# A change to a kernel

A Trainium2 kernel in raw Bass. Each change is traced through the code before it is run; then its result is given, and at the end why.

## The inputs

From the reference program:

~~~python
kernel_name = 'mk_hybrid_d2_jaxref_r8_a6b881'
~~~

The reference program's inputs, by name, type and shape:

~~~text
L0_attn_a_x: float32 [2, 1024, 128]
L0_attn_a_Wq: float32 [128, 128]
L0_attn_a_bq: float32 [128]
L0_attn_a_Wk: float32 [128, 128]
L0_attn_a_bk: float32 [128]
L0_attn_a_Wv: float32 [128, 128]
L0_attn_a_bv: float32 [128]
L0_attn_a_Wo: float32 [128, 128]
L0_attn_a_bo: float32 [128]
L0_attn_b_wqk: float32 [128, 128]
L0_attn_b_wov: float32 [128, 128]
L0_ffn_gate_w: float32 [8, 128]
L0_ffn_w1: float32 [8, 128, 128]
L0_ffn_b1: float32 [8, 128]
L0_ffn_w2: float32 [8, 128, 128]
L0_ffn_b2: float32 [8, 128]
L0_ffn_w3: float32 [8, 128, 128]
L0_ffn_b3: float32 [8, 128]
L0_ffn_sw1: float32 [256, 128]
L0_ffn_sw2: float32 [256, 128]
L0_ffn_sw3: float32 [128, 256]
L1_attn_a_Wq: float32 [128, 128]
L1_attn_a_bq: float32 [128]
L1_attn_a_Wk: float32 [128, 128]
L1_attn_a_bk: float32 [128]
L1_attn_a_Wv: float32 [128, 128]
L1_attn_a_bv: float32 [128]
L1_attn_a_Wo: float32 [128, 128]
L1_attn_a_bo: float32 [128]
L1_attn_a_pos_emb: float32 [1, 8, 125]
L1_attn_b_qA: float32 [4, 4, 4]
L1_attn_b_qS: float32 [4, 32, 32]
L1_attn_b_qb: float32 [128]
L1_attn_b_kA: float32 [4, 4, 4]
L1_attn_b_kS: float32 [4, 32, 32]
L1_attn_b_kb: float32 [128]
L1_attn_b_vA: float32 [4, 4, 4]
L1_attn_b_vS: float32 [4, 32, 32]
L1_attn_b_vb: float32 [128]
L1_attn_b_oA: float32 [4, 4, 4]
L1_attn_b_oS: float32 [4, 32, 32]
L1_attn_b_ob: float32 [128]
L1_attn_b_g1: float32 [128]
L1_attn_b_b1: float32 [128]
L1_attn_b_g2: float32 [128]
L1_attn_b_b2: float32 [128]
L1_ffn_Wqkv: float32 [6, 128, 3072]
L1_ffn_q_scale: float32 [6, 64]
L1_ffn_k_scale: float32 [6, 64]
L1_ffn_Wo: float32 [6, 1024, 128]
L1_ffn_ln_g: float32 [6, 128]
L1_ffn_ln_b: float32 [6, 128]
L1_ffn_W1: float32 [6, 128, 682]
L1_ffn_b1: float32 [6, 682]
L1_ffn_W2: float32 [6, 341, 128]
L1_ffn_b2: float32 [6, 128]
~~~

## The kernel

This version passes the check below. Parts that the changes do not touch are left out, as marked.

~~~python
from contextlib import ExitStack
import numpy as np
import concourse.bass as bass
from concourse import mybir
F32 = mybir.dt.float32
BF16 = mybir.dt.bfloat16
ALU = mybir.AluOpType
ACT = mybir.ActivationFunctionType
AX = mybir.AxisListType.X
P = 128
B, L, D = 2, 1024, 128
NT = B * L // P
TB = L // P
NG = NT // 4
EPS = 1e-5
NEG = -3.0e38
FAR = -1.0e25
A_WIN, A_H, A_DH = 64, 16, 8
E_N, I_SH = 8, 256
H, DH = 16, 8
DEPTH, LH, LD, LW = 6, 16, 64, 32
INNER = LH * LD
HID = int(D * 4 * 2 / 3)
HCH = [128, 128, HID - 256]
HALF = LD // 2
def over(ap, axis, shape):
    return ap.unsqueeze(axis).to_broadcast(shape)
class Chain:
    def __init__(self, engine, sem):
        self.engine, self.sem, self.n = engine, sem, 0
    def step(self, instruction):
        self.n += 1
        instruction.then_inc(self.sem, 1)
    def wait(self):
        self.engine.wait_ge(self.sem, self.n)
def build(nc, t, out):
    ctx = ExitStack()
    with ctx:
        te, ve, ac, gp, sp = nc.tensor, nc.vector, nc.scalar, nc.gpsimd, nc.sync
        every = []
        def signals(names):
            made = [ctx.enter_context(nc.semaphore(n)) for n in names.split()]
            every.extend(made)
            return made
# ... lines 45 to 48 left out
        V, G = Chain(ve, dve_own), Chain(gp, pool_own)
        PS = ctx.enter_context(nc.psum_tensor("PS", [P, 8, 512], F32))
        def flat(a, b):
            return PS[:, a:b, :].rearrange("p a b -> p (a b)")
        X = sb("X", P, NT, D)
        ident = sb("ident", P, P)
# ... lines 55 to 71 left out
        def load(*pairs):
            for dst, src in pairs:
                sp.dma_start(dst, src).then_inc(loaded, 16)
            sp.wait_ge(loaded, 16 * len(pairs))
# ... lines 76 to 88 left out
        def norm_root(g):
            gp.wait_ge(var_out, g + 1)
            gp.tensor_tensor(rstd[:, g % 2, :], rstd[:, g % 2, :], minus_half[:, 0:4], ALU.pow).then_inc(rstd_out)
        def norm_apply(g, src, xn, turned=True, affine=None):
# ... lines 93 to 128 left out
        qk_mm, v_mm, sc_mm, p_turn, pv_mm, o_turn, o_mm = signals("a_qk_mm a_v_mm a_sc_mm a_p_turn a_pv_mm a_o_turn a_o_mm")
        kT_out, qT_out, exp_out, pT_out, oT_out = signals("a_kT_out a_qT_out a_exp_out a_pT_out a_oT_out")
        km_out, vc_out, sub_out, o_out, add_out, bias_out = signals(
            "a_km_out a_vc_out a_sub_out a_o_out a_add_out a_bias_out")
        def window_attention():
            with ExitStack() as own:
                def sl(name, *shape):
                    return own.enter_context(nc.sbuf_tensor("a_" + name, list(shape), F32))
                W_K, VR = A_WIN + P, 4
                wq, wk, wv, wo = (sl(n, P, D) for n in ("wq", "wk", "wv", "wo"))
# ... lines 139 to 144 left out
                vc = sl("vc", P, VR, 2, A_H, A_DH + 1)
# ... lines 146 to 150 left out
                G.wait()
# ... lines 152 to 155 left out
                sp.wait_ge(loaded, 16 * 11)
                fence()
                def xw(i, a, b):
# ... lines 159 to 174 stand in the diff
                        te.matmul(PS[:, 0, P:P + W_K], wk[:, :], xw(i, 0, W_K), start=True, stop=True).then_inc(qk_mm)
                    def scores(i, k):
                        par = i % 2
                        te.wait_ge(qT_out, i + 1)
# ... lines 179 to 181 left out
                        for c in range(2):
                            for g in (2 * k, 2 * k + 1):
                                rows = slice(32 * g, 32 * g + 32)
                                m = te.matmul(PS[A_WIN * c:A_WIN * (c + 1), 4 + g, :], qT[rows, par, A_WIN * c:A_WIN * (c + 1)],
                                              kTm[rows, par, :, A_WIN * c:A_WIN * c + P], start=True, stop=True)
                        m.then_inc(sc_mm)
                    def turn(i, n):
# ... lines 189 to 217 stand in the diff
                    te.wait_ge(xT_out, NG)
# ... lines 219 to 244 stand in the diff
                        if i >= 1:
                            ac.wait_ge(km_out, i)
                        ac.activation(kT[:, :], PS[:, 0, P:P + W_K], ACT.Identity, bias=bk[:, 0:1]).then_inc(kT_out)
                        if i >= 2:
                            ac.wait_ge(sc_mm, 2 * (i - 1))
                        ac.activation(qT[:, i % 2, :], PS[:, 0, 0:P], ACT.Identity, bias=bq[:, 0:1]).then_inc(qT_out)
                    def exponent(i, k):
                        sh = S[:, i % 2, 8 * k:8 * k + 8, :]
                        ac.wait_ge(sub_out, 2 * i + k + 1)
                        ac.activation(sh, sh, ACT.Exp, scale=float(A_DH) ** -0.5).then_inc(exp_out)
                    def turned(i, n):
                        ac.wait_ge(p_turn, 4 * i + n + 1)
                        if i >= 2:
                            ac.wait_ge(pv_mm, i - 1)
                        ac.copy(pT[:, i % 2, 4 * n:4 * n + 4, :].rearrange("p a b -> p (a b)"), PS[:, 2 + n % 2, :]).then_inc(pT_out)
                    for g in range(NG):
# ... lines 261 to 287 stand in the diff
                        banks = PS[:, 4 + 2 * k:6 + 2 * k, :].rearrange("p b (h k) -> p (b h) k", k=P)
                        m8 = mx[:, 8 * k:8 * k + 8]
                        ve.wait_ge(sc_mm, 2 * i + k + 1)
                        if i % TB == 0:
                            V.step(ve.tensor_scalar(banks[0:A_WIN, :, 0:A_WIN], banks[0:A_WIN, :, 0:A_WIN], NEG, None, ALU.add))
                            V.wait()
                        V.step(ve.tensor_reduce(m8, banks, AX, ALU.max))
                        V.wait()
                        if i >= 2:
# ... lines 297 to 303 stand in the diff
                        if i >= 1:
                            ve.wait_ge(o_turn, i)
                        ve.tensor_tensor(o[:, :].rearrange("p (h d) -> p h d", h=A_H), got[:, :, 0:A_DH],
                                         over(rs[:, :], 2, [P, A_H, A_DH]), ALU.mult).then_inc(o_out)
                    def residual(i):
                        ve.wait_ge(o_mm, i + 1)
                        ve.wait_ge(bias_out, 1)
                        ve.tensor_tensor(X[:, i, :], PS[:, 3, 0:D], X[:, i, :], ALU.add).then_inc(add_out)
                    norm_stats(0, X)
                    for g in range(NG):
                        if g < NG - 1:
                            norm_stats(g + 1, X)
# ... lines 316 to 328 stand in the diff
                            values_copy(i + 2)
                def pool():
                    for g in range(NG):
                        norm_root(g)
                    for i in range(NT):
# ... lines 334 to 337 left out
                        gp.tensor_tensor(kTm[:, par, :, :], over(kT[:, :], 1, [P, 4, W_K]),
                                         over(headmask[:, :], 2, [P, 4, W_K]), ALU.mult).then_inc(km_out)
                        if i == 1:
                            gp.wait_ge(xn_out, NG)
                            gp.tensor_tensor(X[:, :, :], X[:, :, :], over(bo[:, :], 1, [P, NT, D]), ALU.add).then_inc(bias_out)
                pe()
                act()
                dve()
# ... lines 346 to 360 stand in the diff
                sw3 = sl("sw3", P, 2, D)
                lower = sl("lower", P, E_N, E_N)
                sc = sl("sc", P, NT, E_N)
                mask = sl("mask", P, NT, E_N)
# ... lines 365 to 376 stand in the diff
                     (sw12[:, :], t["f_sw12T"]), (sw3[:, :, :], t["f_sw3T"].rearrange("(c p) d -> p c d", p=P)),
                     (lower[:, :, :].rearrange("p a b -> p (a b)"), row("f_lower", E_N * E_N)))
                fence()
                def xt(i):
# ... lines 381 to 400 stand in the diff
                        te.matmul(PS[:, 4, :], xt(i), sw12[:, :], start=True, stop=True).then_inc(up_mm)
                    def down(i):
                        for n, bank in ((0, 7), (1, 5)):
                            te.wait_ge(hT_out, 2 * i + n + 1)
                            if i >= 1 and n == 0:
                                te.wait_ge(y_out, 2 * i - 1)
# ... lines 407 to 417 stand in the diff
                        m.then_inc(z_mm)
# ... lines 419 to 439 stand in the diff
                    ac.wait_ge(scores_out, 1)
# ... lines 441 to 466 stand in the diff
                        ve.wait_ge(sc_exp, 1)
                        V.step(ve.tensor_reduce(r1[:, :], sc[:, :, :], AX, ALU.add))
                        V.wait()
                        V.step(ve.reciprocal(r1[:, :], r1[:, :]))
# ... lines 471 to 476 stand in the diff
                        ve.tensor_tensor(gt4, rival, own_s, ALU.is_gt)
                        V.step(ve.tensor_tensor(eq4, rival, own_s, ALU.is_equal))
                        V.wait()
                        V.step(ve.tensor_tensor(eq[:, :, :], eq[:, :, :],
                                                over(lower[:, :, :].rearrange("p a b -> p (a b)"), 1, [P, NT, E_N * E_N]), ALU.mult))
                        V.wait()
                        V.step(ve.tensor_tensor(gt[:, :, :], gt[:, :, :], eq[:, :, :], ALU.add))
# ... lines 484 to 543 stand in the diff
                pool()
                fence()
        q_mm, xv_mm, s_mm, s_turn, out_mm = signals("b_q_mm b_xv_mm b_s_mm b_s_turn b_out_mm")
        exp1_out, pT1_out, QT_out, XV_out, S_out, nmx_out, rs_out, oadd_out = signals(
            "b_exp_out b_pT_out b_QT_out b_XV_out b_S_out b_nmx_out b_rs_out b_add_out")
        def causal_attention():
            with ExitStack() as own:
                def sl(name, *shape):
                    return own.enter_context(nc.sbuf_tensor("b_" + name, list(shape), F32))
# ... lines 553 to 560 left out
                def pe():
                    def scores(i):
                        bank = 2 * (i % 2)
                        if i >= 2:
                            te.wait_ge(S_out, i - 1)
                        for n in range(2):
                            at = A_WIN + (i // TB) * L + n * 512
                            m = te.matmul(PS[:, bank + n, :], QT[:, i * P:(i + 1) * P], XNT[:, at:at + 512], start=True, stop=True)
                        m.then_inc(s_mm)
                    def values(i):
# ... lines 571 to 587 left out
                    for g in range(NG):
# ... lines 589 to 595 left out
                        for j in range(4):
                            at = A_WIN + (4 * g + j) * P
# ... lines 598 to 606 left out
                def act():
                    def exponent(i):
                        par = i % 2
                        ac.wait_ge(nmx_out, i + 1)
                        if i >= 2:
                            ac.wait_ge(rs_out, i - 1)
                        ac.activation(S[:, par, :], S[:, par, :], ACT.Exp, bias=nmx[:, par:par + 1],
                                      accum_out=sm[:, par:par + 1]).then_inc(exp1_out)
# ... lines 615 to 625 left out
                def dve():
                    def scores(i):
# ... lines 628 to 658 left out
                def pool():
                    for g in range(NG):
                        norm_root(g)
# ... lines 662 to 675 left out
                def sl(name, *shape):
                    return own.enter_context(nc.sbuf_tensor("c_" + name, list(shape), F32))
# ... lines 678 to 767 left out
                def pool():
                    for g in range(NG):
                        norm_root(g)
# ... lines 771 to 809 left out
        def linear_attention():
            f, S4 = 4, D // 4
            with ExitStack() as own:
                def sl(name, *shape):
                    return own.enter_context(nc.sbuf_tensor("d_" + name, list(shape), F32))
# ... lines 815 to 904 left out
                def dve_attend():
                    at = np.float32(np.pi / 2) * np.arange(1, B + 1, dtype=np.float32) / np.float32(B)
# ... lines 907 to 961 left out
        sq_out, V_out, r_copy, e_out, wT_out, ov_out, ot_out, ln_out, y0_out = signals(
            "l_sq_out l_V_out l_r_copy l_exp_out l_wT_out l_O_out l_oT_out l_ln_out l_y0_out")
        rq_out, rk_out, ssr_out, ss_out, rn_out, ms_out, rsum_out, y_add = signals(
# ... lines 965 to 970 left out
        NL, FG = NT * DEPTH, NG * DEPTH
        def local_stack(tag):
            with ExitStack() as own:
                def sl(name, *shape, dtype=F32):
                    return own.enter_context(nc.sbuf_tensor(tag + name, list(shape), dtype))
# ... lines 976 to 980 left out
                w2 = sl("w2", P, 2, 3, D)
                b1 = sl("b1", P, 2, 2, 3)
# ... lines 983 to 985 left out
                mask = sl("mask", P, 2, 2 * LW, dtype=BF16)
                ident_b = sl("ident_b", P, P, dtype=BF16)
                sq = sl("sq", P, 2, INNER)
                ssq, y0, itm = (sl(n, P, 2 * LH) for n in ("ssq", "y0", "itm"))
# ... lines 990 to 999 left out
                sm, rs = sl("sm", P, 2 * 8), sl("rs", P, 2 * 8)
                O, oT = sl("O", P, 8, 2, LD), sl("oT", P, 8, P)
# ... lines 1002 to 1014 stand in the diff
                UP = (0, 4, 2)
                def phase(s, k):
                    g, r = divmod(s - k, 4)
                    return g if r == 0 and 0 <= g < FG else None
                def past(s, k):
                    return max(0, min(FG, (s - k) // 4 + 1))
                def at_ge(engine, sem, value):
                    if value > 0:
                        engine.wait_ge(sem, value)
# ... lines 1024 to 1027 left out
                def pe():
# ... lines 1029 to 1032 left out
                    def scores(n):
# ... lines 1034 to 1073 left out
                    def project_v(n):
                        te.wait_ge(rq_out, min(n + 3, NL))
                        for r in range(2):
                            wv = weights(n, 2 * INNER, 3 * INNER).rearrange("p (c r d) -> p r c d", r=2, d=LD)[:, r, :, :]
# ... lines 1078 to 1085 left out
                    def values(n):
# ... lines 1087 to 1112 left out
                    def output(n):
                        te.wait_ge(ot_out, 2 * n + 2)
                        te.wait_ge(ms_out, 2 * min(n + 2, NL))
                        at_ge(te, y_add, n)
                        for c in range(8):
                            m = te.matmul(PS[:, 5, 0:D], oT[:, c, :], wo[:, layer(n) % 2, c, :], start=(c == 0), stop=(c == 7))
                        m.then_inc(out_pr)
# ... lines 1120 to 1124 left out
                    def up(s, g, c):
                        l, n, bank = g // NG, HCH[c], UP[c]
# ... lines 1127 to 1136 left out
                    def down(s, g):
                        te.wait_ge(h_out, 3 * g + 3)
                        te.wait_ge(ms_out, 2 * min(s + 1, NL))
                        for j in range(4):
                            for c, n in enumerate((P, P, HCH[2] + 1)):
                                m = te.matmul(PS[:, 4, j * D:(j + 1) * D], hT[0:n, c, j * P:(j + 1) * P], w2[0:n, g // NG % 2, c, :],
                                              start=(c == 0), stop=(c == 2))
                        m.then_inc(f_down)
# ... lines 1145 to 1150 left out
                    for s in range(-2, 4 * FG + 8):
                        widened, narrowed, turned = phase(s, 6), phase(s, 7), phase(s, 8)
# ... lines 1153 to 1182 left out
                def act():
# ... lines 1184 to 1199 left out
                    def squares(n, c):
                        at_ge(ac, ssr_out, 2 * n + c - 1 if n else 0)
                        for b in range(2):
                            ac.wait_ge((q_pr, k_pr)[c], 2 * n + b + 1)
                            ac.activation(sq[:, c, b * 512:(b + 1) * 512], PS[:, 2 * c + b, :], ACT.Square).then_inc(sq_out)
                    def values_out(n):
                        ac.wait_ge(val_mm, n + 1)
                        at_ge(ac, ot_turn, 2 * n)
                        for r in range(2):
                            ac.copy(O[:, :, r, :], PS[:, 6 + r, :].rearrange("p (c d) -> p c d", d=LD)).then_inc(ov_out)
# ... lines 1210 to 1218 left out
                    def turned(n, c):
                        for b in range(2):
                            ac.wait_ge(r_turn, 4 * n + (0 if c else 2) + b + 1)
                            at_ge(ac, sim_mm, n)
                            if c and n % 2:
                                at_ge(ac, halo_out, (n - 1) // 2)
                            lo = slot(n)
                            dst = kT[:, 4 * b:4 * b + 4, lo:lo + P] if c else qT[:, 4 * b:4 * b + 4, :]
                            ac.copy(dst, PS[:, 2 * c + b, :].rearrange("p (c q) -> p c q", c=4)).then_inc(r_copy)
                    def copy_x(count, g):
# ... lines 1229 to 1233 left out
                        ac.copy(XST[64:, g * 512 + 1:g * 512 + 1 + n], PS[64:, 4, 0:n]).then_inc(XST_out)
# ... lines 1235 to 1240 left out
                    def copy_norm(g):
# ... lines 1242 to 1245 left out
                        ac.activation(xnT[:, :], PS[:, 4, :], ACT.Identity, scale=lng[:, l % 2, :], bias=lnb[:, l % 2, :]).then_inc(nT_out)
                    def gelu(g, c):
                        n, at = HCH[c], 3 * g + c
                        ac.wait_ge(f_up, at + 1)
                        at_ge(ac, h_out, at - 1)
                        ac.activation(gl[0:n, at % 2, :], PS[0:n, UP[c], :], ACT.Gelu, bias=b1[0:n, g // NG % 2, 1, c:c + 1]).then_inc(gelu_out)
                    ac.preload_act_table_set("natural_log_exp_and_others")
                    for g in range(NG):
# ... lines 1254 to 1272 stand in the diff
                        if 1 <= s <= NL:
                            output_turned(s - 1)
                        if widened is not None:
                            copy_norm(widened)
                        if xT is not None and xT < FG - NG:
# ... lines 1278 to 1287 left out
                def dve():
                    def softmax(n):
# ... lines 1290 to 1296 left out
                        ve.tensor_tensor(Pm[:, n % 2, :, 0, :], banks[0], over(mx[:, 0, :], 2, [P, 8, 2 * LW]), ALU.subtract).then_inc(ms_out)
                        V.wait()
                        ve.tensor_tensor(Pm[:, n % 2, :, 1, :], banks[1], over(mx[:, 1, :], 2, [P, 8, 2 * LW]), ALU.subtract).then_inc(ms_out)
                    def rotate(n, c):
# ... lines 1301 to 1307 left out
                        for b in range(2):
                            ve.wait_ge(sq_out, 4 * n + 2 * c + b + 1)
# ... lines 1310 to 1317 left out
                    def sums(n):
                        ve.wait_ge(e_out, 2 * n + 2)
                        V.wait()
                        V.step(ve.tensor_reduce(sm[:, :], Pm[:, n % 2, :, :, :].rearrange("p c r k -> p (c r) k"), AX, ALU.add))
                        V.wait()
# ... lines 1323 to 1335 stand in the diff
                        if l:
                            ve.wait_ge(x_turn, NG * l + i // 4 + 1)
                        else:
                            ve.wait_ge(x_turn, i // 4 + 1)
                        ve.tensor_tensor(Y[:, i, :], PS[:, 5, 0:D], Y[:, i, :], ALU.add).then_inc(y_add)
                    def statistics(g):
                        ve.wait_ge(shifted, 64 * (g // 2 + 1) + 48 * ((g + 1) // 2))
                        V.wait()
# ... lines 1344 to 1347 left out
                        V.wait()
# ... lines 1349 to 1351 left out
                        V.wait()
                        ve.tensor_tensor(fneg[:, :], zero[:, :], fmv[:, :, 0], ALU.subtract)
                        ve.tensor_tensor(frs[:, :], fmv[:, :, 1], eps[:, :], ALU.add).then_inc(fvar_out)
                    def middle(g):
                        ve.wait_ge(froot_out, g + 1)
                        at_ge(ve, xnorm_out, g)
                        ve.tensor_tensor(fmid[:, :], fneg[:, :], frs[:, :], ALU.mult).then_inc(fmid_out)
                    def gate(g, c):
                        n, at = HCH[c], 3 * g + c
                        ve.wait_ge(gelu_out, at + 1)
# ... lines 1362 to 1377 left out
                    for s in range(-2, 4 * FG + 8):
                        widened, narrowed, measured = phase(s, 6), phase(s, 7), phase(s, 5)
# ... lines 1380 to 1575 left out
    scale = ((half + f(0.4 * LD)) / f(1.4 * LD))[None, :] ** power[:, None]
    scale = np.concatenate([scale, scale], -1)
# ... lines 1578 to 1598 left out
        for part in "ASb":
# ... lines 1600 to 1623 left out
~~~

## The check

Each version is built for the chip and then run in the instruction-level simulator with its race detector on. The run must end, and the outputs must be finite and agree with the reference within bounds. A version can fail by a data race, a semaphore race, a deadlock, NaN or inf, wrong values, a read of memory that it has not written, or a refusal by the build. The simulator fills memory that was never written with NaN and refuses most reads of bytes that still belong to an earlier tile.

## Change 1, to the kernel above

~~~diff
--- before.py
+++ after.py
@@ -159,16 +159,16 @@
                     return XNT[:, i * P + a:i * P + b]
                 def pe():
                     def project_v(i):
-                        if i >= 4:
-                            te.wait_ge(o_out, i - 3)
                         if i >= 1:
                             te.wait_ge(vc_out, i)
+                        if i >= 3:
+                            te.wait_ge(pT_out, 4 * (i - 3) + 3)
                         for c in range(2):
-                            m = te.matmul(PS[:, 1, c * P:(c + 1) * P], xw(i, A_WIN * c, A_WIN * c + P), wv[:, :], start=True, stop=True)
+                            m = te.matmul(PS[:, 2, c * P:(c + 1) * P], xw(i, A_WIN * c, A_WIN * c + P), wv[:, :], start=True, stop=True)
                         m.then_inc(v_mm)
                     def project_qk(i):
-                        if i >= 4:
-                            te.wait_ge(oT_out, i - 3)
+                        if i >= 5:
+                            te.wait_ge(oT_out, i - 4)
                         if i >= 1:
                             te.wait_ge(qT_out, i)
                         te.matmul(PS[:, 0, 0:P], wq[:, :], xw(i, A_WIN, W_K), start=True, stop=True)
@@ -189,29 +189,32 @@
                         te.wait_ge(exp_out, 2 * i + n // 2 + 1)
                         if 4 * i + n >= 2:
                             te.wait_ge(pT_out, 4 * i + n - 1)
-                        if i >= 2 and n == 1:
-                            te.wait_ge(add_out, i - 1)
+                        if n == 0:
+                            te.wait_ge(vc_out, min(i + 3, NT))
+                        if i >= 3 and n == 1:
+                            te.wait_ge(add_out, i - 2)
                         for h in range(4):
                             m = te.transpose(PS[:, 2 + n % 2, h * P:(h + 1) * P], S[:, i % 2, 4 * n + h, :], ident[:, :])
                         m.then_inc(p_turn)
-                    def values(i):
-                        te.wait_ge(vc_out, min(i + 4, NT))
-                        te.wait_ge(pT_out, 4 * i + 4)
-                        if i >= 1:
+                    def values(i, n):
+                        te.wait_ge(vc_out, i + 1)
+                        te.wait_ge(pT_out, 4 * i + n + 1)
+                        if i >= 1 and n == 0:
                             te.wait_ge(o_out, i)
-                        for h in range(A_H):
+                        for h in range(4 * n, 4 * n + 4):
                             for c in range(2):
-                                m = te.matmul(PS[A_WIN * c:A_WIN * (c + 1), 1, 2 * P + h * (A_DH + 1):2 * P + (h + 1) * (A_DH + 1)],
+                                m = te.matmul(PS[A_WIN * c:A_WIN * (c + 1), 1, h * (A_DH + 1):(h + 1) * (A_DH + 1)],
                                               pT[:, i % 2, h, A_WIN * c:A_WIN * (c + 1)], vc[:, i % VR, c, h, :],
                                               start=True, stop=True)
-                        m.then_inc(pv_mm)
+                        if n == 3:
+                            m.then_inc(pv_mm)
                     def turn_o(i):
                         te.wait_ge(o_out, i + 1)
-                        te.wait_ge(qT_out, min(i + 4, NT))
+                        te.wait_ge(qT_out, min(i + 5, NT))
                         te.transpose(PS[:, 0, 0:P], o[:, :], ident[:, :]).then_inc(o_turn)
                     def output(i):
                         te.wait_ge(oT_out, i + 1)
-                        te.wait_ge(pT_out, 4 * min(i + 2, NT))
+                        te.wait_ge(pT_out, 4 * min(i + 3, NT))
                         te.matmul(PS[:, 3, 0:D], oT[:, :], wo[:, :], start=True, stop=True).then_inc(o_mm)
                     for g in range(NG):
                         norm_turn(g, xn4[:, g % 2, :, :])
@@ -219,26 +222,36 @@
                     for i in range(2):
                         project_qk(i)
                         project_v(i)
-                    for i in range(NT + 3):
+                    for i in range(NT + 4):
+                        turned, valued, out = 1 <= i <= NT, 2 <= i < NT + 2, 3 <= i < NT + 3
                         if i < NT:
                             scores(i, 0)
-                        if i >= 3:
-                            output(i - 3)
-                        if 2 <= i < NT + 2:
-                            values(i - 2)
-                        if 1 <= i <= NT:
+                        if i >= 4:
+                            output(i - 4)
+                        if turned:
                             turn(i - 1, 0)
+                        if valued:
+                            values(i - 2, 0)
+                        if out:
+                            turn_o(i - 3)
+                        if turned:
                             turn(i - 1, 1)
+                        if valued:
+                            values(i - 2, 1)
                         if i < NT:
                             scores(i, 1)
-                        if 1 <= i <= NT:
+                        if turned:
                             turn(i - 1, 2)
+                        if valued:
+                            values(i - 2, 2)
+                        if i + 2 < NT:
+                            project_qk(i + 2)
+                        if turned:
                             turn(i - 1, 3)
-                        if 2 <= i < NT + 2:
-                            turn_o(i - 2)
+                        if valued:
+                            values(i - 2, 3)
                         if i + 2 < NT:
                             project_v(i + 2)
-                            project_qk(i + 2)
                 def act():
                     def project(i):
                         ac.wait_ge(qk_mm, i + 1)
@@ -261,27 +274,33 @@
                         norm_copy(g, kept_T(g))
                     for i in range(2):
                         project(i)
-                    for i in range(NT + 2):
-                        for k in range(2):
-                            if i < NT:
-                                exponent(i, k)
-                            if 1 <= i <= NT:
-                                turned(i - 1, 2 * k)
-                                turned(i - 1, 2 * k + 1)
-                        if i >= 2:
-                            ac.wait_ge(o_turn, i - 1)
-                            if i >= 3:
-                                ac.wait_ge(o_mm, i - 2)
+                    for i in range(NT + 3):
+                        if 1 <= i <= NT:
+                            turned(i - 1, 0)
+                        if i >= 3:
+                            ac.wait_ge(o_turn, i - 2)
+                            if i >= 4:
+                                ac.wait_ge(o_mm, i - 3)
                             ac.copy(oT[:, :], PS[:, 0, 0:P]).then_inc(oT_out)
+                        if 1 <= i <= NT:
+                            turned(i - 1, 1)
+                        if i < NT:
+                            exponent(i, 0)
+                        if 1 <= i <= NT:
+                            turned(i - 1, 2)
                         if i + 2 < NT:
                             project(i + 2)
+                        if 1 <= i <= NT:
+                            turned(i - 1, 3)
+                        if i < NT:
+                            exponent(i, 1)
                 def dve():
                     def values_copy(i):
                         ve.wait_ge(v_mm, i + 1)
                         if i >= VR:
                             ve.wait_ge(pv_mm, i - VR + 1)
                         for c in range(2):
-                            m = ve.tensor_tensor(vc[:, i % VR, c, :, 0:A_DH], PS[:, 1, c * P:(c + 1) * P].rearrange("p (h d) -> p h d", h=A_H),
+                            m = ve.tensor_tensor(vc[:, i % VR, c, :, 0:A_DH], PS[:, 2, c * P:(c + 1) * P].rearrange("p (h d) -> p h d", h=A_H),
                                                  bv[:, :].rearrange("p (h d) -> p h d", h=A_H), ALU.add)
                         m.then_inc(vc_out)
                     def softmax(i, k):
@@ -297,7 +316,7 @@
                             ve.wait_ge(p_turn, 4 * (i - 1))
                         ve.tensor_tensor(S[:, i % 2, 8 * k:8 * k + 8, :], banks, over(m8, 2, [P, 8, P]), ALU.subtract).then_inc(sub_out)
                     def divide(i):
-                        got = PS[:, 1, 2 * P:2 * P + A_H * (A_DH + 1)].rearrange("p (h d) -> p h d", h=A_H)
+                        got = PS[:, 1, 0:A_H * (A_DH + 1)].rearrange("p (h d) -> p h d", h=A_H)
                         ve.wait_ge(pv_mm, i + 1)
                         V.step(ve.reciprocal(rs[:, :], got[:, :, A_DH]))
                         V.wait()
@@ -316,13 +335,13 @@
                         norm_apply(g, X, xn4[:, g % 2, :, :])
                     for i in range(2):
                         values_copy(i)
-                    for i in range(NT + 3):
+                    for i in range(NT + 4):
+                        if 3 <= i < NT + 3:
+                            divide(i - 3)
                         if i < NT:
                             softmax(i, 0)
-                        if i >= 3:
-                            residual(i - 3)
-                        if 2 <= i < NT + 2:
-                            divide(i - 2)
+                        if i >= 4:
+                            residual(i - 4)
                         if i < NT:
                             softmax(i, 1)
                         if i + 2 < NT:
@@ -346,15 +365,16 @@
                 pool()
                 fence()
         gate_mm, up_mm, h_turn, y_mm, sg_turn, z_mm = signals("f_gate_mm f_up_mm f_h_turn f_y_mm f_sg_turn f_z_mm")
-        sc_exp, silu_out, sgs_out, hT_out, sT_out = signals("f_sc_exp f_silu_out f_sgs_out f_hT_out f_sT_out")
-        gate_out, scores_out, hin_out, x3_out, sg_out, y_out, x3_used, zadd_out, x3m_out = signals(
-            "f_gate_out f_scores_out f_hin_out f_x3_out f_sg_out f_y_out f_x3_used f_zadd_out f_x3m_out")
+        sc_exp, silu_out, sgs_out, hT_out, sT_out, x3_out = signals("f_sc_exp f_silu_out f_sgs_out f_hT_out f_sT_out f_x3_out")
+        gate_out, scores_out, mask_out, hin_out, sg_out, y_out, y3_out, zadd_out = signals(
+            "f_gate_out f_scores_out f_mask_out f_hin_out f_sg_out f_y_out f_y3_out f_zadd_out")
+        x3m_out, tree_out = signals("f_x3m_out f_tree_out")
         def mixture(tag):
             with ExitStack() as own:
                 def sl(name, *shape):
                     return own.enter_context(nc.sbuf_tensor(tag + name, list(shape), F32))
                 gate = sl("gate", P, E_N)
-                w13 = sl("w13", P, E_N, 2, D)
+                w13 = sl("w13", P, 2, E_N, D)
                 w2 = sl("w2", P, E_N, D)
                 b1, b2, b3 = (sl(n, P, E_N, D) for n in ("b1", "b2", "b3"))
                 sw12 = sl("sw12", P, 2 * I_SH)
@@ -365,12 +385,12 @@
                 r1 = sl("r1", P, NT)
                 gt, eq = sl("gt", P, NT, E_N * E_N), sl("eq", P, NT, E_N * E_N)
                 hin, x3 = sl("hin", P, 2, E_N, D), sl("x3", P, 2, E_N, D)
-                hT, y8 = sl("hT", P, E_N, D), sl("y8", P, E_N, D)
-                sg, sT, y1 = sl("sg", P, I_SH), sl("sT", P, I_SH), sl("y1", P, D)
+                hT, y8 = sl("hT", P, E_N, D), sl("y8", P, 2, E_N, D)
+                sg, sT = sl("sg", P, I_SH), sl("sT", P, I_SH)
                 def spread(name):
                     return t[name].rearrange("e d -> (e d)").rearrange("(a n) -> a n", a=1).to_broadcast([P, E_N * D])
-                load((gate[:, :], t["f_gateT"]), (w13[:, :, 0, :], t["f_w1T"].rearrange("e d h -> d e h")),
-                     (w13[:, :, 1, :], t["f_w3T"].rearrange("e d h -> d e h")), (w2[:, :, :], t["f_w2T"].rearrange("e h d -> h e d")),
+                load((gate[:, :], t["f_gateT"]), (w13[:, 0, :, :], t["f_w1T"].rearrange("e d h -> d e h")),
+                     (w13[:, 1, :, :], t["f_w3T"].rearrange("e d h -> d e h")), (w2[:, :, :], t["f_w2T"].rearrange("e h d -> h e d")),
                      (b1[:, :, :].rearrange("p e d -> p (e d)"), spread("f_b1")),
                      (b2[:, :, :].rearrange("p e d -> p (e d)"), spread("f_b2")),
                      (b3[:, :, :].rearrange("p e d -> p (e d)"), spread("f_b3")),
@@ -381,20 +401,22 @@
                     return XNT[:, A_WIN + i * P:A_WIN + (i + 1) * P]
                 def pe():
                     def turn(i):
-                        for n in range(2):
-                            te.wait_ge(silu_out, 4 * i + 2 * n + 2)
-                            if i >= 1 and n == 0:
+                        for n, bank in ((0, 6), (1, 5)):
+                            te.wait_ge(silu_out, 2 * i + n + 1)
+                            if i >= 1 and n == 1:
                                 te.wait_ge(y_out, 2 * i)
                             elif i >= 1:
-                                te.wait_ge(hT_out, 2 * i)
+                                te.wait_ge(hT_out, 2 * i - 1)
                             for e in range(4 * n, 4 * n + 4):
-                                m = te.transpose(PS[:, 5 + n, (e % 4) * P:(e % 4 + 1) * P], hin[:, i % 2, e, :], ident[:, :])
+                                m = te.transpose(PS[:, bank, (e % 4) * P:(e % 4 + 1) * P], hin[:, i % 2, e, :], ident[:, :])
                             m.then_inc(h_turn)
                     def up(i):
                         for n in range(4):
-                            if i >= 1:
-                                te.wait_ge(x3_out, 4 * (i - 1) + n + 1)
-                            te.matmul(PS[:, n, :], xt(i), w13[:, 2 * n:2 * n + 2, :, :].rearrange("p e k h -> p (e k h)"),
+                            if i >= 1 and n < 2:
+                                te.wait_ge(hin_out, 2 * (i - 1) + n + 1)
+                            elif i >= 1:
+                                te.wait_ge(x3_out, 2 * (i - 1) + n - 1)
+                            te.matmul(PS[:, n, :], xt(i), w13[:, n // 2, 4 * (n % 2):4 * (n % 2) + 4, :].rearrange("p e h -> p (e h)"),
                                       start=True, stop=True).then_inc(up_mm)
                         if i >= 1:
                             te.wait_ge(zadd_out, i)
@@ -407,11 +429,12 @@
                             for e in range(4 * n, 4 * n + 4):
                                 m = te.matmul(PS[:, bank, (e % 4) * D:(e % 4 + 1) * D], hT[:, e, :], w2[:, e, :], start=True, stop=True)
                             m.then_inc(y_mm)
-                    def shared(i):
+                    def shared_turn(i):
                         te.wait_ge(sg_out, i + 1)
                         for j in range(2):
                             m = te.transpose(PS[:, 4, j * P:(j + 1) * P], sg[:, j * P:(j + 1) * P], ident[:, :])
                         m.then_inc(sg_turn)
+                    def shared_down(i):
                         te.wait_ge(sT_out, i + 1)
                         for j in range(2):
                             m = te.matmul(PS[:, 4, I_SH:I_SH + D], sT[:, j * P:(j + 1) * P], sw3[:, j, :], start=(j == 0), stop=(j == 1))
@@ -419,21 +442,20 @@
                     for g in range(NG):
                         norm_turn(g, xn4[:, g % 2, :, :])
                         te.wait_ge(xT_out, g + 1)
-                        if g >= 2:
-                            te.wait_ge(gate_out, g - 1)
                         for j in range(4):
-                            m = te.matmul(PS[:, 1 + g % 2, j * E_N:(j + 1) * E_N], xt(4 * g + j), gate[:, :], start=True, stop=True)
+                            m = te.matmul(PS[:, 1 + g, j * E_N:(j + 1) * E_N], xt(4 * g + j), gate[:, :], start=True, stop=True)
                         m.then_inc(gate_mm)
                     te.wait_ge(gate_out, NG)
                     for i in range(NT + 1):
                         if i:
                             turn(i - 1)
+                            shared_down(i - 1)
                         if i < NT:
                             up(i)
                         if i:
                             down(i - 1)
                         if i < NT:
-                            shared(i)
+                            shared_turn(i)
                 def act():
                     for g in range(NG):
                         norm_copy(g, kept_T(g))
@@ -441,26 +463,36 @@
                     ac.activation(sc[:, :, :], sc[:, :, :], ACT.Exp).then_inc(sc_exp)
                     for i in range(NT + 1):
                         if i:
-                            for n in range(2):
+                            for n, bank in ((0, 6), (1, 5)):
                                 ac.wait_ge(h_turn, 2 * (i - 1) + n + 1)
                                 if i >= 2:
-                                    ac.wait_ge(y_mm, 2 * (i - 1))
-                                ac.copy(hT[:, 4 * n:4 * n + 4, :].rearrange("p a b -> p (a b)"), PS[:, 5 + n, :]).then_inc(hT_out)
+                                    ac.wait_ge(y_mm, 2 * (i - 2) + n + 1)
+                                ac.copy(hT[:, 4 * n:4 * n + 4, :].rearrange("p a b -> p (a b)"), PS[:, bank, :]).then_inc(hT_out)
                         if i < NT:
-                            for k in range(4):
-                                h = hin[:, i % 2, 2 * k:2 * k + 2, :]
-                                ac.wait_ge(hin_out, 4 * i + k + 1)
+                            for n in range(2):
+                                h = hin[:, i % 2, 4 * n:4 * n + 4, :]
+                                ac.wait_ge(hin_out, 2 * i + n + 1)
                                 ac.activation(h, h, ACT.Silu).then_inc(silu_out)
                             ac.wait_ge(up_mm, 5 * i + 5)
                             if i >= 1:
                                 ac.wait_ge(sg_turn, i)
                             ac.activation(sg[:, :], PS[:, 4, 0:I_SH], ACT.Silu).then_inc(sgs_out)
+                            if i >= 2:
+                                ac.wait_ge(y3_out, i - 1)
+                            if i == 0:
+                                ac.wait_ge(mask_out, 1)
+                            for n in range(2):
+                                for e in range(4 * n, 4 * n + 4):
+                                    m = ac.activation(x3[:, i % 2, e, :], PS[:, 2 + n, (e % 4) * D:(e % 4 + 1) * D], ACT.Copy, scale=sc[:, i, e:e + 1])
+                                m.then_inc(x3_out)
                             ac.wait_ge(sg_turn, i + 1)
+                            if i >= 1:
+                                ac.wait_ge(z_mm, i)
                             ac.copy(sT[:, :], PS[:, 4, 0:I_SH]).then_inc(sT_out)
                 def dve():
-                    def choose():
-                        all3, four = [P, NT, E_N], [P, NT, E_N, E_N]
-                        ve.wait_ge(gate_out, NG)
+                    all3, four = [P, NT, E_N], [P, NT, E_N, E_N]
+                    def scores():
+                        V.wait()
                         V.step(ve.tensor_reduce(r1[:, :], sc[:, :, :], AX, ALU.max))
                         V.wait()
                         ve.tensor_tensor(sc[:, :, :], sc[:, :, :], over(r1[:, :], 2, all3), ALU.subtract).then_inc(scores_out)
@@ -471,6 +503,7 @@
                         V.wait()
                         V.step(ve.tensor_tensor(sc[:, :, :], sc[:, :, :], over(r1[:, :], 2, all3), ALU.mult))
                         V.wait()
+                    def choose():
                         gt4 = gt[:, :, :].rearrange("p t (a b) -> p t a b", a=E_N)
                         eq4 = eq[:, :, :].rearrange("p t (a b) -> p t a b", a=E_N)
                         rival, own_s = over(sc[:, :, :], 2, four), over(sc[:, :, :], 3, four)
@@ -484,60 +517,69 @@
                         V.wait()
                         V.step(ve.tensor_reduce(mask[:, :, :], gt4, AX, ALU.add))
                         V.wait()
-                        V.step(ve.tensor_scalar(mask[:, :, :], mask[:, :, :], 1.5, None, ALU.is_lt))
-                        V.wait()
+                        ve.tensor_scalar(mask[:, :, :], mask[:, :, :], 1.5, None, ALU.is_lt).then_inc(mask_out)
                     def up(i):
-                        par = i % 2
                         if i >= 2:
                             ve.wait_ge(h_turn, 2 * (i - 1))
-                        for e in range(E_N):
-                            if e % 2 == 0:
-                                ve.wait_ge(up_mm, 5 * i + e // 2 + 1)
-                            at = (e % 2) * 256
-                            m = ve.scalar_tensor_tensor(hin[:, par, e, :], PS[:, e // 2, at:at + D], sc[:, i, e:e + 1], b1[:, e, :],
-                                                        ALU.mult, ALU.add)
-                            x = ve.scalar_tensor_tensor(x3[:, par, e, :], PS[:, e // 2, at + D:at + 2 * D], sc[:, i, e:e + 1], b3[:, e, :],
-                                                        ALU.mult, ALU.add)
-                            if e % 2:
-                                m.then_inc(hin_out)
-                                x.then_inc(x3_out)
+                        for n in range(2):
+                            ve.wait_ge(up_mm, 5 * i + n + 1)
+                            for e in range(4 * n, 4 * n + 4):
+                                m = ve.scalar_tensor_tensor(hin[:, i % 2, e, :], PS[:, n, (e % 4) * D:(e % 4 + 1) * D], sc[:, i, e:e + 1], b1[:, e, :],
+                                                            ALU.mult, ALU.add)
+                            m.then_inc(hin_out)
+                    def gated(i):
                         ve.wait_ge(sgs_out, i + 1)
                         ve.tensor_tensor(sg[:, :], sg[:, :], PS[:, 4, I_SH:], ALU.mult).then_inc(sg_out)
                     def down(i):
+                        y = y8[:, i % 2, :, :]
+                        if i >= 2:
+                            ve.wait_ge(tree_out, i - 1)
                         for n, bank in ((0, 7), (1, 5)):
                             ve.wait_ge(y_mm, 2 * i + n + 1)
-                            ve.tensor_tensor(y8[:, 4 * n:4 * n + 4, :], PS[:, bank, :].rearrange("p (e d) -> p e d", e=4),
+                            ve.tensor_tensor(y[:, 4 * n:4 * n + 4, :], PS[:, bank, :].rearrange("p (e d) -> p e d", e=4),
                                              b2[:, 4 * n:4 * n + 4, :], ALU.add).then_inc(y_out)
                         ve.wait_ge(x3m_out, i + 1)
                         ve.wait_ge(y_out, 2 * i + 2)
-                        ve.tensor_tensor(y8[:, :, :], y8[:, :, :], x3[:, i % 2, :, :], ALU.mult).then_inc(x3_used)
-                        ve.wait_ge(x3_used, i + 1)
-                        V.step(ve.tensor_reduce(y1[:, :], y8[:, :, :].rearrange("p e d -> p d e"), AX, ALU.add))
-                        V.wait()
-                        ve.wait_ge(zadd_out, i + 1)
-                        V.step(ve.tensor_tensor(X[:, i, :], X[:, i, :], y1[:, :], ALU.add))
+                        ve.tensor_tensor(y, y, x3[:, i % 2, :, :], ALU.mult).then_inc(y3_out)
                     norm_stats(0, X)
                     for g in range(NG):
                         if g < NG - 1:
                             norm_stats(g + 1, X)
                         norm_apply(g, X, xn4[:, g % 2, :, :])
+                    for g in range(NG):
                         ve.wait_ge(gate_mm, g + 1)
-                        ve.tensor_copy(sc[:, 4 * g:4 * g + 4, :], PS[:, 1 + g % 2, 0:4 * E_N].rearrange("p (j e) -> p j e", j=4)).then_inc(gate_out)
-                    choose()
+                        ve.tensor_copy(sc[:, 4 * g:4 * g + 4, :], PS[:, 1 + g, 0:4 * E_N].rearrange("p (j e) -> p j e", j=4)).then_inc(gate_out)
+                    ve.wait_ge(gate_out, NG)
+                    scores()
+                    for i in range(NT + 1):
+                        if i:
+                            ve.wait_ge(z_mm, i)
+                            ve.tensor_tensor(X[:, i - 1, :], PS[:, 4, I_SH:I_SH + D], X[:, i - 1, :], ALU.add).then_inc(zadd_out)
+                        if i < NT:
+                            up(i)
+                            gated(i)
+                        if i == 0:
+                            choose()
+                        if i:
+                            down(i - 1)
+                def pool():
+                    for g in range(NG):
+                        norm_root(g)
                     for i in range(NT + 1):
                         if i < NT:
-                            up(i)
+                            x = x3[:, i % 2, :, :]
+                            gp.wait_ge(x3_out, 2 * i + 2)
+                            G.step(gp.tensor_tensor(x, x, b3[:, :, :], ALU.add))
+                            G.wait()
+                            gp.tensor_tensor(x, x, over(mask[:, i, :], 2, [P, E_N, D]), ALU.mult).then_inc(x3m_out)
                         if i:
-                            down(i - 1)
-                        if i < NT:
-                            ve.wait_ge(z_mm, i + 1)
-                            ve.tensor_tensor(X[:, i, :], PS[:, 4, I_SH:I_SH + D], X[:, i, :], ALU.add).then_inc(zadd_out)
-                def pool():
-                    for g in range(NG):
-                        norm_root(g)
-                    for i in range(NT):
-                        gp.wait_ge(x3_out, 4 * i + 4)
-                        gp.tensor_tensor(x3[:, i % 2, :, :], x3[:, i % 2, :, :], over(mask[:, i, :], 2, [P, E_N, D]), ALU.mult).then_inc(x3m_out)
+                            y = y8[:, (i - 1) % 2, :, :]
+                            gp.wait_ge(y3_out, i)
+                            for n in (4, 2, 1):
+                                G.step(gp.tensor_tensor(y[:, 0:n, :], y[:, 0:n, :], y[:, n:2 * n, :], ALU.add))
+                                G.wait()
+                            gp.wait_ge(zadd_out, i)
+                            gp.tensor_tensor(X[:, i - 1, :], X[:, i - 1, :], y[:, 0, :], ALU.add).then_inc(tree_out)
                 pe()
                 act()
                 dve()
@@ -1002,13 +1044,14 @@
                 xsh, xnorm = sl("xsh", P, 2, 4, D), xn4[:, 0, :, :]
                 xnT = xn4[:, 1, :, :].rearrange("p j d -> p (j d)")
                 fst, fmv, frs, fmid, fneg = sl("fst", P, 4, 6), sl("fmv", P, 4, 2), sl("frs", P, 4), sl("fmid", P, 4), sl("fneg", P, 4)
-                tiny, zero, eps = sl("tiny", P, 2 * LH), sl("zero", P, 4), sl("eps", P, 4)
+                sums2 = sl("sums2", P, 2 * LH, 2)
+                zero, eps = sl("zero", P, 4), sl("eps", P, 4)
                 gl, hT = xT4, sl("hT", P, 3, 512)
                 load((mask[:, :, :], t["l_mask"]), (ident_b[:, :], t["ident_b"]))
                 for part in (XST[64:, :], xsh[0:1, :, :, :], kT[:, :, 0:LW], Vt[:, :, :]):
                     G.step(gp.memset(part, 0.0))
                     G.wait()
-                for part, value in ((hT[64:, 2, :], 1.0), (tiny[:, :], 1e-24), (zero[:, :], 0.0), (eps[:, :], EPS)):
+                for part, value in ((hT[64:, 2, :], 1.0), (sums2[:, :, :], 1e-24), (zero[:, :], 0.0), (eps[:, :], EPS)):
                     G.step(gp.memset(part, value))
                     G.wait()
                 fence()
@@ -1254,19 +1297,24 @@
                         copy_x(g, g)
                     for s in range(-2, 4 * FG + 8):
                         widened, xT = phase(s, 6), phase(s, 8)
+                        narrowed = phase(s, 7) is not None
+                        if narrowed and s + 2 < NL:
+                            squares(s + 2, 0)
                         if 0 <= s + 1 < NL:
                             first_roots(s + 1)
                         if 1 <= s <= NL:
                             weights_turned(s - 1)
-                        if s + 2 < NL:
+                        if not narrowed and s + 2 < NL:
                             squares(s + 2, 0)
                         if widened is not None:
                             normalise(widened)
                         if s + 2 < NL:
                             squares(s + 2, 1)
+                        if narrowed and 1 <= s <= NL:
+                            values_out(s - 1)
                         if 0 <= s < NL:
                             exponents(s)
-                        if 1 <= s <= NL:
+                        if not narrowed and 1 <= s <= NL:
                             values_out(s - 1)
                         if 0 <= s < NL:
                             copy_v(s)
@@ -1323,13 +1371,13 @@
                         at_ge(ve, pn_out, n)
                         ve.reciprocal(rs[:, :], sm[:, :]).then_inc(rsum_out)
                     def square_sums(n):
+                        for c in range(2):
+                            ve.wait_ge(sq_out, 4 * n + 2 * c + 2)
+                            ve.tensor_reduce(sums2[:, c * LH:(c + 1) * LH, 0], sq[:, c, :].rearrange("p (h d) -> p h d", d=LD), AX, ALU.add).then_inc(ssr_out)
+                        ve.wait_ge(ssr_out, 2 * n + 2)
                         if n:
                             ve.wait_ge(rn_out, n)
-                        for c in range(2):
-                            ve.wait_ge(sq_out, 4 * n + 2 * c + 2)
-                            ve.tensor_reduce(ssq[:, c * LH:(c + 1) * LH], sq[:, c, :].rearrange("p (h d) -> p h d", d=LD), AX, ALU.add).then_inc(ssr_out)
-                        ve.wait_ge(ssr_out, 2 * n + 2)
-                        ve.tensor_tensor(ssq[:, :], ssq[:, :], tiny[:, :], ALU.max).then_inc(ss_out)
+                        ve.tensor_reduce(ssq[:, :], sums2[:, :, :], AX, ALU.max).then_inc(ss_out)
                     def output_add(n):
                         l, i = layer(n), n % NT
                         ve.wait_ge(out_pr, n + 1)
~~~

### Trace

1. Hunks in order.
 - Attention `project_v`: output moves from bank 1 to bank 2, columns 0 to 255; the wait on `o_out` becomes one on `pT_out`. `project_qk`: `oT_out` threshold slackened by one.
 - `turn`, `values(i, n)`, `turn_o`, `output`: values go to bank 1 columns 0 to 143, in four quarters.
 - PE, ACT and DVE loops: one more trip, new order. `values_copy` reads bank 2, `divide` reads bank 1 from column 0.
 - Mixture: signals renamed, `w13` is [P, 2, E_N, D], `y8` doubled, `y1` gone, x3 made on ACT, bias, mask and tree sum on Pool, gate banks 1 + g.
 - Local stack: `tiny` becomes `sums2`; ACT order changes when `narrowed`; `square_sums` uses a max reduce.

2. Attention PE order. NT = 16, NG = 4. Prologue: qk0, v0, qk1, v1. Trip i: scores(i,0), output(i-4), turn(i-1,0), values(i-2,0), turn_o(i-3), turn(i-1,1), values(i-2,1), scores(i,1), turn(i-1,2), values(i-2,2), project_qk(i+2), turn(i-1,3), values(i-2,3), project_v(i+2).

3. Bank 2 carries v, turn n=0 and turn n=2. project_v(i) runs in trip i-2, after turn(i-3,3). It waits `pT_out >= 4(i-3)+3`, which is the copy of turn(i-3,2), the last user of bank 2. For i = 3 that is 3, matching trip 1's turn(0,2). For i = 2, trip 0 has no turn, and `vc_out >= 2` covers v1. Next, turn(i-1,0) in trip i waits `vc_out >= min(i+2, 16)`, with i-1 as argument: v0 to v(i+1) copied. The last v issued before it is project_v(i+1), in trip i-1. Covered. Does the next user of bank 2, turn(j,2), wait for the copy of turn(j,0)? `pT_out >= 4j+1` covers it.

4. Bank 3 carries turns n=1,3 and output. turn(i-1,1) waits `add_out >= i-3`, meaning residual 0 to i-4; output(i-4) was issued earlier in the same trip. Matches. output(i-4) waits `pT_out >= 4*min(i-1,16)`, tiles to i-2, whose last turn was in trip i-1. For i = 19: 4*16. Matches.

5. Bank 1: values(i-2,0) waits `o_out >= i-2`, so divide(i-3) has finished reading. Divide reads after `pv_mm >= i+1`, raised on the last matmul of n=3. PE matmuls complete in program order, so the single increment is sound. The pT waits: values(i,n) waits `4i+n+1`, chunks 4n to 4n+3 of heads; range(4n, 4n+4) for n up to 3 covers 16 heads, matching A_H. Each trip uses pT parity i%2; `turned` for i>=2 waits `pv_mm >= i-1`, tile i-2 done. Good.

6. Bank 0: q at 0:128, k at 128:320, turn_o at 0:128. turn_o(i-3) in trip i waits `qT_out >= min(i+2,16)`; the last project_qk is i+1, in trip i-1. The kT copy precedes the qT copy on ACT's FIFO, and qT's completion follows in-order; both read bank 0 at PE-disjoint columns, but turn_o starts only after the later instruction's increment. project_qk(i+2) waits `oT_out >= i-2`: turn_o(i-3) copied. And `qT_out >= i+2`. Good.

7. ACT order in trip i: turned(i-1,0), oT copy (waits `o_turn >= i-2`, `o_mm >= i-3`), turned(i-1,1), exponent(i,0), turned(i-1,2), project(i+2), turned(i-1,3), exponent(i,1). Does this cycle? turn(i-1,0) needs `exp_out >= 2(i-1)+1`: exponent(i-1,0), trip i-1. turn(i-1,2) needs exponent(i-1,1), end of trip i-1. turn_o(i-3) needs `o_out >= i-2`: divide(i-3), DVE trip i's first, needing `pv_mm >= i-2`, values(i-3,3), PE trip i-1. That needs `pT_out` 4(i-3)+4, old. Fine.

8. exponent(i,0) needs softmax(i,0) on DVE, needing scores(i,0) at the start of PE's trip, and divide(i-3) before it. softmax(i,k) for i>=2 waits on `p_turn`; the visible line `ve.wait_ge(p_turn, 4 * (i - 1))` asks turns up to tile i-2, finished in PE trip i-1. divide(i-3) waits `o_turn >= i-3`: turn_o(i-4), PE trip i-1. residual(i-4) waits `o_mm >= i-3`: output(i-4), PE trip i, needing `oT_out >= i-3`, copied in ACT trip i-1, and `pT_out >= 4(i-1)`, ACT trip i-1. values_copy(i+2) waits `v_mm >= i+3` from PE end of trip i and `pv_mm >= i-1` when i+2 >= 4: values(i-2,3), PE trip i before project_v. No cycle.

9. scores(i,1) in PE precedes turn(i-1,2); ACT's exponent(i,0) precedes turned(i-1,2) and depends only on softmax(i,0). softmax(i,0) follows divide(i-3), which needs nothing from PE trip i. turn(i-1,2) needs `pT_out >= 4(i-1)+1`, done. turn(i-1,3) needs 4(i-1)+2, and project_qk(i+2) before it needs `qT_out >= i+2`, ACT trip i-1. ACT's project(i+2) waits `km_out >= i+2`: Pool's km for tile i+1, needing kT_out i+2, from trip i-1. Its `sc_mm >= 2(i+1)` is scores(i,1), which PE issues earlier in the trip. Pool's own left-out waits on tile i+1 probably involve scores(i-1); the lines are not printed. Last trips: ACT runs i to 18, oT copy index 15 at i = 18 with `o_turn >= 16`, PE trip 18 turn_o(15). PE trip 19 output(15). DVE trip 19 residual(15). Counts agree.

10. Could bank 1 readers differ in pool-visible rows? vc slot i%4: values_copy(i) waits `pv_mm >= i-3`, tile i-4 done. Closed. PE reads of vc(i) wait `vc_out >= i+1`. Also bank 2 at mixed starts: project_v(0) after norm_turn. The bank `norm_turn` uses is not printed, and `norm_copy` for all groups precedes: `te.wait_ge(xT_out, NG)` closes it for norm transposes, whatever bank they used.

11. The bank-2 collision question: values_copy(i) on DVE reads bank 2 while ACT reads bank 2 for turned? turned(.,0) follows turn(.,0), which waited on vc_out through all issued v's; project_v waited for pT of n=2. Exclusive. Bank 3: residual against turned n=1: turn n=1 waited add_out. ACT's read of n=3 against output: waited pT_out. Bank 1: only PE and DVE. Bank 0: PE and ACT.

12. Mixture buffers. `w13[:, 0, :, :]` from w1T "d e h"; up n matmul takes half n//2 and experts 4(n%2) to +4: 512 columns. Banks 0,1 hold w1 products, banks 2,3 w3 products. Bank 4 holds sw12 (512), then transposes at 0:256, then z at 256:384. Load pair count comes from `len(pairs)`, unchanged. The load semaphore reset is in the left-out fence lines. y8 grows 4 KiB a partition and y1 drops 0.5 KiB; total cannot be formed because lines are left out.

13. Gate phase: gate matmuls write banks 1 to 4, one each, without waits on `gate_out`. norm_turn's bank is left out; formerly banks 1 and 2 were used for gates alongside, and bank 3/4 are newly exposed. If norm_turn used bank 3 or 4, ACT's norm_copy could meet a PE gate write in it. But each gate matmul g waits `xT_out >= g+1`, so norm_copy(g) has read. norm_turn(g+1) then writes another bank; if it were bank 4 or 3, the gate there would be overwritten only for g+1 after the gate. Gate 2 writes bank 3, then norm_turn(3) follows. The deciding line is unseen. The attention phase shows all eight banks in use, so nothing there identifies norm_turn's bank. Local-stack lines use separate code. No fault can be rested on it.

14. DVE gate order: all norm_apply first, then gate copies. xn4 has two slots; norm_apply(g) must wait on transposes, supplied by PE norm_turn(g-2), which does not depend on gate_out now. The removed wait `te.wait_ge(gate_out, g - 1)` protected bank reuse that no longer exists. `te.wait_ge(gate_out, NG)` precedes up(0). norm_stats(g+1) sees X; Pool norm_root(g) precedes the rest of Pool. Fine.

15. scores(): `V.wait()` on an already-issued count, then tensor_reduce over sc. The sc copies signal gate_out; `ve.wait_ge(gate_out, NG)` orders them. subtract signals scores_out; ACT exp; sc_exp; r1 sum; sc multiplied, V.wait. r1 subtract-read against later r1 writes: ordered through scores_out then sc_exp. Good.

16. Main loop. PE trip i: turn(i-1), shared_down(i-1), up(i), down(i-1), shared_turn(i). ACT: hT copies(i-1), silu(i), sg silu(i), x3(i), sT copy(i). DVE: z add(i-1), up(i), gated(i), choose at 0, down(i-1). Pool: bias and mask(i), tree(i-1).

17. Trip 0: up(0) writes banks 0 to 4. DVE up(0) waits up_mm 1 and 2; hin_out 1, 2. scalar operand sc was finished by V.wait. ACT silu, `up_mm >= 5`, sg silu, sgs_out 1. gated(0): sg times PS bank 4 upper half; ACT's read of bank 4 ended by sgs_out. sg_out 1. ACT: `mask_out >= 1`, then x3 = PS * sc as Copy with a pointer scale. mask_out comes after choose; it also makes sc visible to ACT: mask_out is raised after V.wait'ed steps. shared_turn(0) waits sg_out 1, writing bank 4 at 0:256; gated is finished reading. sT copy waits sg_turn 1. Is x3 legal: Copy with a per-partition scale tensor? ACTIVATE computes `func(scale * in + bias)`, with scale as a [128,1] pointer, and Copy is listed among functions. Whether Copy treats a pointer scale the same is only noted as operand handling; the bias there defaults to an immediate, and scale is the ordinary field.

18. Pool 0: x3_out 2; add b3, G.wait, multiply by mask; x3m_out 1. mask reaches Pool through mask_out -> ACT -> x3_out. b3 was loaded before fence. Reference: (w3x*score + b3)*mask, as before.

19. Trip 1. PE turn(0): n=0 bank 6 waits silu_out 1; n=1 bank 5 silu_out 2. shared_down(0): sT_out 1; writes bank 4 256:384; z_mm 1. Bank 4's users: ACT sT copy finished, gated finished. start=True clears bank bits; the transposes accumulate nothing. up(1): n=0,1 wait hin_out 1,2; n=2,3 wait `x3_out >= 1`, `>= 2` (i-1=0: 0+n-1 = 1, 2). Then `zadd_out >= 1`, writing bank 4. DVE z add(0) waits z_mm 1. sT copy is covered because shared_down waited sT_out. down(0): bank 7 waits hT_out 1, bank 5 waits hT_out 2, whose copy read bank 5; correct. For i>=1, n=0 waits `y_out >= 2i-1`. shared_turn(1).

20. turn(i) for i>=1: n=0 bank 6 waits `hT_out >= 2i-1`, the n=0 copy of tile i-1. n=1 bank 5 waits `y_out >= 2i`: DVE's read of down(i-1)'s bank 5. hT copy(i-1) waits `y_mm >= 2(i-2)+n+1`: the down of tile i-2 for that half has read hT. For i = 2, n = 0: 1. Good.

21. Deadlock test at trip i. turn(i-1) n=1 needs y_out 2(i-1): DVE down(i-2), in DVE trip i-1, which waits on y_mm of down(i-2), PE trip i-1. Its y_out increments precede the x3m wait. PE trip i-1's shared_turn(i-1) needs gated(i-1), before down(i-2) on DVE. Good. DVE trip i's z add(i-1) needs shared_down(i-1), PE trip i, after turn(i-1), whose needs are silu_out 2i from ACT trip i-1, and sT_out i from ACT trip i-1. DVE up(i) for i>=2 waits `h_turn >= 2(i-1)`: turn(i-2), done.

22. ACT x3(i) waits `y3_out >= i-1`: DVE down(i-2), reading x3 slot parity i, DVE trip i-1. It waits x3m_out i-1: Pool trip i-2. Pool order: x3(i-2), tree(i-3); tree(i-3) waits y3_out i-2, from DVE trip i-2, and zadd_out i-2. DVE down(i) waits `tree_out >= i-1`, tile i-2 of the same y8 parity; at DVE trip i+1, Pool's tree(i-2) is in Pool trip i-1, before x3m(i). Feasible: tree(i-2) needs y3_out i-1 from down(i-2), DVE trip i-1. No cycle. At the end DVE trip 16: down(15) waits tree_out 14; tree(13), Pool trip 14.

23. x3_out of ACT trip i and Pool's rewrite: ACT x3(i) overwrites the slot after y3_out i-1, when DVE's multiply of tile i-2 is done and Pool's earlier add too. sg: ACT sg silu(i) waits `sg_turn >= i`, shared_turn(i-1) has read sg. sT: copy waits `z_mm >= i`. hin: DVE up(i) waits h_turn 2(i-1). Silu in place on hin after hin_out. Good.

24. Bank 4 at trip i between ACT sT copy(i) and others: shared_turn(i) done; next writer shared_down(i) waits sT_out. DVE z add reads 4 while ACT? sg silu(i) waits up_mm 5i+5, which waited zadd_out i. Exclusive. Banks 0,1: DVE reads only, PE rewrites after hin_out. Banks 2,3: ACT reads only. Banks 5,6: ACT hT copies, then bank 5 down, DVE y read, turn waits y_out. Bank 5 write of turn is after DVE read; fine.

25. X update race: DVE writes X[i] (zadd_out) then Pool adds y after zadd_out i. Pool wait of `zadd_out >= i` covers tile i-1. Tree: n=4: rows 0:4 += 4:8; 2; 1; each G.wait'ed; y[:,0] then added. In-place y of DVE: `y` is an AP reused as out; y_out wait precedes. y8 slot rewrite waits tree_out. tree_out order and final fence follow. sums equal the old reduce to rounding.

26. Chain G inside Pool's loop: G.step counts on the shared pool_own, and each wait immediately follows. Increments outside G use x3m_out and tree_out. Semaphore count: names f_x3_used gone, f_mask_out, f_y3_out, f_tree_out added: two more in all. Is the semaphore limit near? Names printed are about a hundred; no pressure is visible. Are any names cleared by fence for the second mixture? `every.extend(made)` includes new ones; `x3_out` moves lists only.

27. Pool reads b3 with one 32-bit partition range, SBUF only; no PSUM operand. Mask broadcast over axis 2: [P, E_N] to [P, E_N, D]. Good. The name `mask` and `scores` inside dve shadow nothing used elsewhere; `choose` uses `four` and `scores` uses `all3` from dve's scope.

28. Local stack: sums2 [P, 32, 2] memset to 1e-24; column 0 overwritten by the add-reduce, column 1 stays 1e-24. Reduce max over two gives max(ss, 1e-24), as before. Output `sums2[:, c*16:(c+1)*16, 0]` is [P,16], input reduced [P,16,64] to 16. `ssq` [P,32]. Old tile n-1's reader of sums2 is on the same DVE; is the write after the max-reduce's completion? `ss_out` of n-1 is not waited by DVE explicitly. It is in-order on one engine, a write after read. Does the race detector count it? The old code guarded with `rn_out >= n`, which reaches ss_out via the other engines, and in the new code tile n's sum writes come before the rn_out wait. However, tile n's `sq_out >= 4n+2` needs ACT squares(n), with ACT's earlier waits; first_roots(n-1), run in ACT before squares(n,0) or after it, consumes ss_out presumably.

29. Follow: normal trip s: first_roots(s+1), then squares(s+2,0). first_roots(s+1) waits ss for tile s+1 (unprinted body), so sq_out of tile s+2 follows ss_out s+2, and DVE's wait orders the write. When narrowed, squares(s+2,0) now precedes first_roots(s+1). Then sq_out 4(s+2)+2 can arrive before ss_out of tile s+1 was observed. So DVE's write of sums2 column 0 for tile s+2 has to be ordered after the max-reduce of tile s+1 by DVE's own waits: `sums` does `V.step` and then `V.wait`, likely in between. DVE `V.step(ve.reciprocal(r1...` waits are for read-after-write, while `ve.tensor_tensor(gt4, rival, own_s, ...)` shows only writes to distinct buffers. For write-after-read: `ve.reciprocal(rs)` in divide follows a multiply reading rs, one tile earlier, with waits between, among them `pv_mm` and, while softmax runs, its `V.wait`. In the kernel `V.wait` guards visibility of writes. The VectorE page says the next op does not start until the pipeline empties, but also that a next op that is not held starts earlier. The write-after-read on sums2 is then likely ordered by a `V.wait` in between, not by the queue.

30. The same question for `ssq`: it is written after `rn_out >= n`, so the readers are done. squares(s+2,0) moved ahead: its `at_ge(ac, ssr_out, 2n+c-1)` with n = s+2, c = 0 is 2n-1, the c=0 sum of tile n-1 (2(n-1)+1), whose buffer sq[:,0] is free. DVE issues square_sums(n-1) before? Its c=0 sum needs sq_out 4(n-1)+2 only, from earlier ACT trips. Now the ssr_out increment of tile n-1 no longer waits on rn_out n-1 first. q_pr for tile s+2 must come from PE without needing first_roots(s+1) in the same trip. PE's lines 1153 to 1182 are left out, as are the DVE loop's, so the order of project_q(s+2) against needs on ACT is not seen.

31. values_out(s-1) moved before exponents(s) when narrowed: it needs `val_mm >= s`, values(s-1) on PE, fed by weights_turned(s-1), earlier in the ACT trip, and `ot_turn >= 2(s-1)`, previous trips. Does PE's values(s-1) need exponents(s)? Its body is unseen; logically weights of tile s-1 only. phase(s,7) non-None needs s = 7, 11, ...; `s+2 < NL` is guarded. Each function still runs exactly once per s: both branches have complementary conditions. squares(s+2,0) originally ran for s+2 >= 0; for s = -2 it gives n = 0, narrowed False. Unchanged.

32. ssr_out is now the gate at 2n+2 before the max reduce: it waits DVE's own writes, giving read-after-write visibility. The other user of ssr_out is ACT. Reduce output [P,32] from [P,32,2] along X. Legal fp32.

33. Weighing. The riskiest new accesses are bank 2 shared by v and the probability transposes, closed by `te.wait_ge(vc_out, min(i + 3, NT))` and `te.wait_ge(pT_out, 4 * (i - 3) + 3)`, and the x3 slot shared by ACT, Pool and DVE, closed by `ac.wait_ge(y3_out, i - 1)`. What stays open is the unprinted norm_turn bank against gate banks 3 and 4, and the unprinted PE order in the local stack. Neither shows a fault, so the forecast is a pass.

Verdict before the run: it passes the check (chance of passing: 77 in 100).

### Result

The version failed with a data race.

~~~text
PsumBankConflict: PSUM bank conflict (core 0): PE WRITE(PS) and the earlier DVE READ(PS) both use PSUM bank 3, partitions 0-31, and nothing orders them: the earlier instruction is DVE instruction #196 and engine PE is only synchronized with DVE instructions through #195.
Prior Instruction I-2392 : DVE TensorTensor wait:S[a_bias_out]>=1 out=[dt.float32@X_set+1664:[[2048, 128], [1, 128]]] in=[dt.float32@PS_set+1536:[[4096, 128], [1, 128]], dt.float32@X_set+1664:[[2048, 128], [1, 128]]] op=AluOpType.add  update:S[a_add_out]++1
Current Instruction I-1596 :  PE Matmult wait:S[a_pT_out]>=64 out=[dt.float32@PS_set+1536:[[4096, 128], [1, 128]]] in=[dt.float32@a_wo_set:[[128, 128], [1, 128]], dt.float32@a_oT_set:[[128, 128], [1, 128]]] start_tensor_calc=True stop_tensor_calc=True tile_size=(128, 128) tile_position=(0, 0)  update:S[a_o_mm]++1
~~~

## Trying a fix

The DVE add touches `X_set+1664`, tile 13: it is `residual(13)`. Its bank 3 read is unordered with a PE matmul waiting `pT_out` 64, `output(14)` in PE trip 18. `output` has no `add_out` wait; `turn(i+2, 1)`, one trip earlier, supplied it. The last, `turn(15, 1)` in trip 16, waits only for 13, residuals 0 to 12. In trip 17 `turn_o(14)` waits `o_out` 15, but the change moved `divide(14)` before `residual(13)`, so that increment no longer covers the read; this fits #195 against #196. `output(15)` against `residual(14)` has the same hole. A repair that keeps the outputs in bank 3 must order each output after the preceding residual. Waiting in `output` covers both tail trips; restoring the DVE order would undo part of the change.

~~~diff
--- before.py
+++ after.py
@@ -216,4 +216,6 @@
                         te.wait_ge(oT_out, i + 1)
                         te.wait_ge(pT_out, 4 * min(i + 3, NT))
+                        if i >= 1:
+                            te.wait_ge(add_out, i)
                         te.matmul(PS[:, 3, 0:D], oT[:, :], wo[:, :], start=True, stop=True).then_inc(o_mm)
                     for g in range(NG):
~~~

`add_out >= i` covers residuals 0 to i-1, including both tail cases. `residual(i-1)` stands in DVE trip i+3 and needs `output(i-1)` from PE trip i+3, while `output(i)` is in trip i+4, so no wait cycle arises. No space or semaphore is added. The remaining risk is a later fault hidden by this one: the unprinted `norm_turn` bank, the mixture hand-offs, or the local stack's reordered work. Chance of passing: 82 in 100.

The patched version passed the check.

The run confirms that ordering `residual(i-1)` before `output(i)` clears the report, and no later fault appeared; the patched version was not run on a chip. The patch cures the fault. Up to `output(13)` its wait repeats order that `turn` already gives; for 14 and 15 it gives up only the unsafe overlap. The pass does not prove the unprinted `norm_turn` banks or each mixture and local-stack hunk separately.

## Why change 1 failed

The deciding rule comes from the Trainium skill's PSUM page: two engines' accesses to one bank and quadrant must be ordered, whether they read or write. The page says the hardware does not arbitrate, so a chip is exposed if the accesses overlap; whether timing makes them overlap is not run.

Before the change, the last `add_out` wait in `turn` reached 14, enough for `output(14)`. For `output(15)`, DVE ran `residual(14)` before `divide(15)`, so the `o_out >= 16` wait in `turn_o(15)` covered it.

The trace in hindsight. Step 4 left the case out. It rightly checked `output` against earlier turns, ending "For i = 19: 4*16. Matches.", but never asked which line makes the previous residual finish before `output` overwrites its result. The `add_out` wait it quoted belongs to `turn`, which stops after trip 16, while outputs continue through trip 19.

Step 11 repeated the gap: "Bank 3: residual against turned n=1: turn n=1 waited add_out". It paired residual with turns and ACT's copy with output, but omitted residual against the next output. Step 33 therefore left the attention phase's bank 3 out of both its riskiest accesses and its open points, and its forecast of a pass was wrong.

Walking trips 17 to 19 with `turned = 1 <= i <= NT`, and comparing the old and new DVE order of `residual` and `divide`, would have exposed it. All these lines are printed.

To carry over. When a software pipeline gains a drain trip or its consumers are reordered, recheck the reuse of each shared buffer, PSUM banks included, in the drain trips, where a wait carried by a stage that has already stopped is gone. List every reader against the next writer, and in PSUM every pair of accesses by two engines to one bank and quadrant, including waits that were only implied by another engine's instruction order.
